# A change to a kernel

A Trainium2 kernel in raw Bass. Each change is traced through the code before it is run; then its result is given, and at the end why.

## The inputs

From the reference program:

~~~python
kernel_name = 'mk_adj_ffn_d2_adj_r2_b71f40'
~~~

The reference program's inputs, by name, type and shape:

~~~text
x: float32 [32, 256, 128]
adj: float32 [32, 256, 256]
L0_gnn_w_se: float32 [3, 128]
L0_gnn_b_se: float32 [3]
L0_gnn_conv1_w: float32 [128, 128, 1]
L0_gnn_bn1_g: float32 [128]
L0_gnn_bn1_b: float32 [128]
L0_gnn_bn1_m: float32 [128]
L0_gnn_bn1_v: float32 [128]
L0_gnn_conv2_w: float32 [128, 128, 17]
L0_gnn_bn2_g: float32 [128]
L0_gnn_bn2_b: float32 [128]
L0_gnn_bn2_m: float32 [128]
L0_gnn_bn2_v: float32 [128]
L0_gnn_w_msg: float32 [128, 128]
L0_gnn_b_msg: float32 [128]
L0_gnn_w_ih: float32 [384, 256]
L0_gnn_b_ih: float32 [384]
L0_gnn_w_hh: float32 [384, 128]
L0_gnn_b_hh: float32 [384]
L0_ffn_W_in: float32 [128, 644]
L0_ffn_conv_w: float32 [384, 4]
L0_ffn_conv_b: float32 [384]
L0_ffn_dt_bias: float32 [4]
L0_ffn_A_log: float32 [4]
L0_ffn_D: float32 [4]
L0_ffn_norm_w: float32 [256]
L0_ffn_W_out: float32 [256, 128]
L0_ffn_W_lin: float32 [128, 128]
L0_ffn_b_lin: float32 [128]
L1_gnn_weight: float32 [128, 128]
L1_gnn_bias: float32 [128]
L1_ffn_router_w: float32 [8, 128]
L1_ffn_w1: float32 [8, 341, 128]
L1_ffn_w2: float32 [8, 128, 341]
L1_ffn_w3: float32 [8, 341, 128]
~~~

## The kernel

This version passes the check below. Parts that the changes do not touch are left out, as marked.

~~~python
from contextlib import ExitStack
import concourse.bass as bass
from concourse import mybir
F32 = mybir.dt.float32
F32R = mybir.dt.float32r
ACT = mybir.ActivationFunctionType
ALU = mybir.AluOpType
AX = mybir.AxisListType
P = 128
BS = 32
N = 256
T = 4
G = 2
S = T * P
STEPS = BS * N // S
NT = STEPS * T
EPS = 1e-5
class Step:
    def __init__(self, u, p, steps=STEPS, mod=2):
        self.u, self.p, self.t, self.steps, self.mod = u, p, mod * u + p, steps, mod
    def back(self, lag):
        q = self.p - lag
        return Step(self.u + q // self.mod, q % self.mod, self.steps, self.mod)
    def live(self):
        return not isinstance(self.t, int) or 0 <= self.t < self.steps
def run_steps(eng, body, lags, steps=STEPS, mod=2):
    head = lags // mod + 1
    for t in range(mod * head):
        body(Step(t // mod, t % mod, steps, mod))
    with eng.Fori(head, steps // mod) as u:
        for p in range(mod):
            body(Step(u, p, steps, mod))
    for t in range(steps, steps + lags):
        body(Step(t // mod, t % mod, steps, mod))
def need(eng, sem, count):
    if isinstance(count, int) and count <= 0:
        return
    eng.wait_ge(sem, count)
def hold(eng, sem, count):
    need(eng, sem, count)
    if not isinstance(count, int):
        eng.nop(nofuse=True)
class Pair:
    def __init__(self, hi, lo):
        self.hi, self.lo = hi, lo
    def __getitem__(self, k):
        return Pair(self.hi[k], self.lo[k])
def product(pe, out, lhsT, rhs, start, stop):
    pe.matmul(out, lhsT.hi, rhs.hi, start=start, stop=False)
    pe.matmul(out, lhsT.hi, rhs.lo, start=False, stop=False)
    return pe.matmul(out, lhsT.lo, rhs.hi, start=False, stop=stop)
class Phase:
    def __init__(self, nc, ctx, name):
        self.nc, self.ctx, self.name, self.sems = nc, ctx, name, []
        ctx.callback(self.clear)
    def clear(self):
        self.nc.clear_and_free_semaphores(self.sems)
        self.nc.all_engine_barrier()
    def sb(self, name, shape, dt=F32):
        return self.ctx.enter_context(self.nc.sbuf_tensor(self.name + name, shape, dt))
    def pair(self, name, shape):
        return Pair(self.sb(name + "_hi", shape, F32R), self.sb(name + "_lo", shape, F32R))
    def psum(self, name, shape):
        return self.ctx.enter_context(self.nc.psum_tensor(self.name + name, shape, F32))
    def sem(self, name):
        self.sems.append(self.nc.alloc_semaphore(name=self.name + name))
        return self.sems[-1]
def column(v):
    return v.rearrange("(p a) -> p a", a=1)
def spread(v, parts=P):
    return bass.AP(v.tensor, v.offset, [[0, parts]] + list(v.ap))
def layer_norm_stats(dve, X, s, stats, mv, stats_done, mv_done):
    for j in range(T):
        dve.bn_stats(stats[:, s.p, j, :], X[:, s.t * T + j, :]).then_inc(stats_done, 1)
    for j in range(T):
        hold(dve, stats_done, T * s.t + j + 1)
        dve.bn_aggr(mv[:, s.p, j, :], stats[:, s.p, j, :]).then_inc(mv_done, 1)
def layer_norm_rstd(pool, s, mv, veps, minus_half, rstd, mv_done, veps_done, rstd_done, xn_ready):
    need(pool, xn_ready, T * (s.t - 1))
    hold(pool, mv_done, T * (s.t + 1))
    pool.tensor_scalar(veps[:, s.p], mv[:, s.p, :, 1], EPS, None, ALU.add).then_inc(veps_done, 1)
    need(pool, veps_done, s.t + 1)
    pool.tensor_tensor(rstd[:, s.p], veps[:, s.p], minus_half[:], ALU.pow).then_inc(rstd_done, 1)
def layer_norm_apply(dve, X, s, xn, mv, rstd, rstd_done, xn_ready):
    need(dve, rstd_done, s.t + 1)
    for j in range(T):
        dve.tensor_scalar(xn[:, j, :], X[:, s.t * T + j, :], mv[:, s.p, j, 0:1], rstd[:, s.p, j:j + 1], ALU.subtract, ALU.mult).then_inc(xn_ready, 1)
def gnn_phase(nc, x_dram, adjT_dram, adj_dram, w, X, norm, eye):
    TAPS = 17
    EVEN, ODD = (TAPS + 1) // 2, TAPS // 2
    PAD = TAPS // 2
    M = N // 2
    MS = M + EVEN - 1
    MP = MS + 2
    INNER = slice(PAD // 2, PAD // 2 + M)
    ME = M + 2
    L0, R0, KD = 0, 32, 27
    with ExitStack() as ctx:
# ... lines 99 to 110 left out
        vecs = sb("vecs", [P, 14])
        BN = {"g1": 0, "b1": 1, "m1": 2, "v1": 3, "g2": 4, "b2": 5, "m2": 6, "v2": 7}
        B_IH, B_HH = 8, 11
# ... lines 114 to 142 left out
        E = sb("E", [P, G, 2, N])
        Am = sb("Am", [P, G, 2, N])
        A = pair("A", [P, G, 2, N])
# ... lines 146 to 187 left out
        dist_done, exp_done, masked, A_split = (sem(s) for s in ("dist_done", "exp_done", "masked", "A_split"))
# ... lines 189 to 193 left out
        back_done, x_updated = sem("back_done"), sem("x_updated")
# ... lines 195 to 201 left out
        def _(sp):
            def body(s):
                if s.live():
                    hold(sp, mv_done, T * (s.t - 1))
                    sp.dma_start(X[:, bass.ts(s.t, T), :], x_dram[bass.ts(s.t, T)].rearrange("t p d -> p t d")).then_inc(x_in[s.p], 16)
                    if isinstance(s.t, int) and s.t == 0:
                        sp.dma_start(vecs[:], w["gnn_vecs"]).then_inc(vecs_in, 16)
                        sp.dma_start(lr_cols[:], w["lr_const"]).then_inc(consts, 16)
                        sp.dma_start(eye[:], w["eye"]).then_inc(eye_in, 16)
# ... lines 211 to 218 left out
        def _(pool):
# ... lines 220 to 236 left out
            pool.tensor_tensor(scales[:, 2:4], b_cols, tmp2[:, 0:2], ALU.subtract).then_inc(bn_ready, 1)
            pool.tensor_tensor(scales[:, 4:6], vecs[:, B_IH:B_IH + 2], vecs[:, B_HH:B_HH + 2], ALU.add).then_inc(bn_ready, 1)
            pool.tensor_scalar(scales[:, 6:7], vecs[:, B_HH + 2:B_HH + 3], 0.5, None, ALU.mult).then_inc(bn_ready, 1)
            pool.wait_ge(bn_ready, 10)
            pool.tensor_scalar(scales[:, 4:6], scales[:, 4:6], 0.5, None, ALU.mult).then_inc(bn_ready, 1)
# ... lines 242 to 269 left out
        def _(act):
# ... lines 271 to 273 left out
            def high_part(k):
                act.wait_ge(w_in[k], 16)
                act.activation(weights[k][0].hi[:], stages[k][:], ACT.Copy).then_inc(w_hi, 1)
            for k in range(FIRST):
                high_part(k)
            act.wait_ge(consts, 16)
            def body(s):
                b = s.back(1)
                if b.live():
                    act.wait_ge(conv2_done, 2 * b.t + 1)
                    need(act, conv_summed, 3 * b.t)
                    act.activation(Bo[:], p_Bo, ACT.Copy).then_inc(Bo_ready, 1)
                    act.wait_ge(nmp_done, b.t + 1)
                    act.activation(nm.hi[:], p_nmp[:], ACT.Copy).then_inc(nmp_hi, 1)
                if s.live():
                    act.wait_ge(xT_done, s.t + 1)
                    need(act, n_done, s.t - 1)
                    need(act, d_ready, s.t - 1)
                    act.activation(xs.hi[:, s.p], p_xT[:], ACT.Copy).then_inc(x_hi_f, 1)
                    act.activation(xf[:, s.p], p_xT[:], ACT.Copy).then_inc(x_hi_f, 1)
                    if isinstance(s.t, int) and s.t == 0:
                        high_part(CONV2)
# ... lines 296 to 300 left out
                if b.live():
                    act.wait_ge(ghn_done, b.t + 1)
                    need(act, rg_ready, b.t)
                    act.activation(gh[:], p_n[:], ACT.Identity, bias=scales[:, 6:7], scale=0.5).then_inc(gh_ready, 1)
                if s.live():
                    act.wait_ge(lr_done, s.t + 1)
# ... lines 307 to 315 left out
                    for h in (h1f, h1.hi):
                        act.activation(h[:, :, :, INNER], p1, ACT.Relu, bias=scales[:, 2:3], scale=scales[:, 0:1]).then_inc(h1_hi_f, 1)
                    if isinstance(s.t, int) and s.t == 0:
                        act.wait_ge(sums_ready, 2)
                        act.activation(conv2s.hi[:], tap_sums[:], ACT.Copy).then_inc(w_hi, 1)
                        high_part(CONV2 + 2)
                    act.wait_ge(msg_biased, s.t + 1)
# ... lines 323 to 326 left out
                    need(act, left_ready, s.t)
                    act.activation(q_hi[:], q[:], ACT.Copy).then_inc(q_hi_ready, 1)
                    act.wait_ge(hs_ready, s.t + 1)
                    need(act, hs_split, s.t)
                    act.activation(hs.hi[:], hsf[:], ACT.Copy).then_inc(hs_hi, 1)
                    act.wait_ge(left_ready, s.t + 1)
                    need(act, dist_done, s.t)
                    act.activation(right[:], left[R0:R0 + KD, :].bitcast(F32), ACT.Copy).then_inc(right_ready, 1)
                if b.live():
                    act.wait_ge(r_done, b.t + 1)
                    need(act, rg_ready, b.t)
                    act.activation(tr[:], p_r[:], ACT.Tanh, bias=scales[:, 4:5], scale=0.5).then_inc(tr_ready, 1)
                    act.wait_ge(z_done, b.t + 1)
                    need(act, g_ready, b.t)
                    act.activation(tz[:], p_z[:], ACT.Tanh, bias=scales[:, 5:6], scale=0.5).then_inc(tz_ready, 1)
                    act.wait_ge(u_ready, b.t + 1)
                    need(act, hT_ready, b.t)
                    act.activation(tn[:], n_arg[:], ACT.Tanh, bias=vecs[:, B_IH + 2:B_IH + 3]).then_inc(tn_ready, 1)
                if s.live():
                    act.wait_ge(dist_done, s.t + 1)
# ... lines 347 to 349 left out
                    for j in range(T):
                        need(act, deg_done, T * s.t + j - 1)
                        act.activation(summed[:, j % 2], adj[:, s.p, j], ACT.Copy, accum_out=norm[:, 0, bass.ds(s.t * T + j, 1)]).then_inc(deg_done, 1)
            run_steps(act, body, 1)
        @block.vector
        def _(dve):
            def body(s):
# ... lines 357 to 369 left out
                if b.live():
                    dve.wait_ge(exp_done, b.t + 1)
                    dve.wait_ge(adj_in[b.p], 16 * (b.u + 1))
                    dve.tensor_tensor(Am[:], E[:], adjT[:, b.p], ALU.mult).then_inc(masked, 1)
                    dve.wait_ge(masked, b.t + 1)
                    need(dve, nmp_done, b.t)
                    dve.tensor_copy(A.hi[:], Am[:]).then_inc(A_split, 1)
# ... lines 377 to 410 left out
                if c.live():
                    dve.wait_ge(back_done, c.t + 1)
                    xt = X[:, bass.ts(c.t, T), :].rearrange("p t d -> p (t d)")
                    dve.tensor_tensor(xt, xt, p_back, ALU.add).then_inc(x_updated, 1)
                if a.live():
                    dve.wait_ge(msg_done, a.t + 1)
# ... lines 417 to 436 left out
                if b.live():
# ... lines 438 to 440 left out
                    if c.live():
                        dve.wait_ge(x_updated, c.t + 1)
                        need(dve, next_norm, c.t)
                    dve.scalar_tensor_tensor(out=v[:], in0=tr[:], scalar=1.0, in1=gh[:], op0=ALU.add, op1=ALU.mult).then_inc(rg_ready, 1)
                if c.live():
                    if not b.live():
                        dve.wait_ge(x_updated, c.t + 1)
                        need(dve, next_norm, c.t)
                    for j in range(T):
# ... lines 450 to 466 left out
        def _(pe):
            pe.wait_ge(eye_in, 16)
            def body(s):
                b, c = s.back(1), s.back(2)
                if isinstance(b.t, int) and b.t == 0:
                    pe.wait_ge(w_split_rest, len(weights) - FIRST + 1)
                if b.live():
                    pe.wait_ge(h1_split, b.t + 1)
# ... lines 475 to 506 left out
                if b.live():
                    need(pe, u_ready, b.t)
                    need(pe, tz_ready, b.t)
                    xb = xs[:, b.p]
                    product(pe, p_n[:], w_hh[:, 2 * P:3 * P], xb, True, True).then_inc(ghn_done, 1)
                    product(pe, p_r[:], w_hh[:, 0:P], xb, True, False)
                    product(pe, p_z[:], w_hh[:, P:2 * P], xb, True, False)
                if s.live():
# ... lines 515 to 519 left out
                    need(pe, nmp_split, s.t)
                    product(pe, p_lr[0:64, :], w_lr[:, :], xb, True, True).then_inc(lr_done, 1)
                    product(pe, p_conv1[:], conv1[:, :], xb, True, True).then_inc(conv1_done, 1)
                    need(pe, v_ready, 2 * s.t)
                    for j in range(T):
                        last = product(pe, p_msg[:, j * P:(j + 1) * P], xb[:, j * P:(j + 1) * P], w_msg[:, :], True, True)
                    last.then_inc(msg_done, 1)
                if b.live():
                    pe.wait_ge(xc_split, b.t + 1)
                    pe.wait_ge(nmp_split, b.t + 1)
                    for k, (bank, done) in enumerate(((p_r, r_done), (p_z, z_done), (p_n, n_done))):
                        if bank is p_n:
                            pe.wait_ge(gh_ready, b.t + 1)
                        product(pe, bank[:], w_ih[:, k * P:(k + 1) * P], xc[:, :], bank is p_n, False)
                        product(pe, bank[:], w_ih[:, (3 + k) * P:(4 + k) * P], nm[:, :], False, True).then_inc(done, 1)
                if s.live():
                    pe.wait_ge(right_ready, s.t + 1)
# ... lines 537 to 544 left out
HEADS = 4
HD = 64
DI = HEADS * HD
DS = 64
XBC = DI + 2 * DS
TAPS = 4
DT, NEG_CUM = 0, 1
def mamba_weights(nc, ctx, w):
    shapes = {
        "w_in": ([P, DI + XBC], w["W_in_zx"]),
        "w_outT": ([P, DI], w["W_outT"]),
        "w_lin": ([P, P], w["W_lin"]),
        "vecs": ([P, 3 * TAPS + 3 + 2], w["mamba_vecs"]),
        "D": ([P, 2], w["D"]),
        "never": ([P, P], w["never"]),
        "b_lin": ([P, P], spread(w["b_lin"])),
    }
    return {name: (ctx.enter_context(nc.sbuf_tensor("m_" + name, shape, F32)), src) for name, (shape, src) in shapes.items()}
def mamba_phase(nc, w, next_weights, X, XT, table, norm, inv, cum_dram, eye):
    SILU, DEC, W_LAG, Y_LAG, GATED, OUT = 1, 1, 2, 2, 3, 4
    NB = 3 * P
    SEQ_ROWS = P - HEADS
    EARLY = STEPS - 3
    with ExitStack() as ctx:
        ph = Phase(nc, ctx, "m_")
        sb, sem = ph.sb, ph.sem
        w_in, w_outT, w_lin, vecs, D, never, b_lin = (next_weights[name][0] for name in ("w_in", "w_outT", "w_lin", "vecs", "D", "never", "b_lin"))
        w_dt = sb("w_dt", [P, SEQ_ROWS + P])
        per_row = sb("per_row", [P, 2])
        A_pos = sb("A_pos", [P, 1])
        ones_row = sb("ones_row", [P, N])
        dt_, dA, cum_ = (sb(s, [P, N]) for s in ("dt", "dA", "cum_rows"))
        w_out = sb("w_out", [P, 2, P])
        minus_half, ones, eps = sb("minus_half", [P, T]), sb("ones", [P, 1]), sb("eps", [P, 1])
        cum = sb("cum", [P, 2, HEADS, S])
        late = sb("late", [P, 2, HEADS, G, P])
# ... lines 581 to 586 left out
        W = sb("W", [P, 2, G, HEADS, NB])
# ... lines 588 to 596 left out
        p_zY = ph.psum("p_zY", [P, 2, S])
        p_hG = ph.psum("p_hG", [P, 2, S])
        p_o = ph.psum("p_o", [P, S])
        p_xh = p_hG[:].rearrange("p a b -> p (a b)").rearrange("p (t d) -> p t d", t=T)
        p_ss = p_zY[:, 0, 0:T]
        p_xT = [p_hG[:, 0], p_hG[:, 1], p_zY[:, 0]]
        p_w2 = p_zY[:, 1, 0:2 * P].rearrange("p (k d) -> p k d", k=2)
        p_dt = p_o[:, 0:N]
        p_turned = [bank.rearrange("p (c d) -> p c d", c=2) for bank in (p_hG[:, 0, 0:N], p_o[:, N:2 * N])]
        names = ("cleared rows_in next_loaded eps_ready ones_ready logs_done rough_done chain inv_ready xn_ready xT_done XT_ready dt_done A_ready "
                 "abs_ready e_ready l_ready u_ready dt_ready dA_ready cum_ready turned_done table_ready written "
                 "consts w2_done w2_ready x_done first_tap taps z_done zs_ready xs_ready B_ready C_ready xh_done xdt_ready G_done "
                 "masked dec_ready W_ready Y_done y2_ready sq_ready sqs_ready ss_done ms_ready rs_ready out_done biased x_updated skip_ready")
        q = {s: sem(s) for s in names.split()}
        cum_in = [sem(f"cum_in{p}") for p in range(2)]
        block = ctx.enter_context(nc.Block())
        END = STEPS + OUT
        def live(s):
            return 0 <= s < STEPS
        @block.sync
        def _(sp):
            sp.dma_start(per_row[:], w["dt_rows"]).then_inc(q["rows_in"], 16)
            sp.wait_ge(q["cleared"], 1)
            sp.dma_start(w_dt[:, SEQ_ROWS:P], w["W_dt"]).then_inc(q["rows_in"], 16)
            for dst, src in next_weights.values():
                sp.dma_start(dst[:], src).then_inc(q["next_loaded"], 16)
            sp.wait_ge(q["cum_ready"], 1)
            sp.dma_start(cum_dram.rearrange("h (j l) -> j h l", l=N), cum_[:]).then_inc(q["written"], 16)
            sp.wait_ge(q["next_loaded"], 16 * len(next_weights))
            sp.wait_ge(q["written"], 16)
            for s in range(STEPS):
                need(sp, q["dec_ready"], 16 * (s - 1))
                sp.dma_start(cum[:, s % 2], cum_dram[:, s * S:(s + 1) * S].partition_broadcast(P)).then_inc(cum_in[s % 2], 16)
        @block.gpsimd
        def _(pool):
# ... lines 632 to 636 left out
            pool.wait_ge(q["consts"], 2)
            pool.wait_ge(q["next_loaded"], 16 * len(next_weights))
            pool.wait_ge(q["xn_ready"], NT)
            bb = b_lin[:].rearrange("p (a d) -> p a d", a=1).broadcast_to([P, 2, P])
            for i in range(END):
                s, o = i, i - OUT
                if live(o):
                    pool.wait_ge(q["sq_ready"], o + 1)
                    need(pool, q["ss_done"], o)
                    pool.tensor_tensor(sqs[:], sq[:, 0], sq[:, 1], ALU.add).then_inc(q["sqs_ready"], 1)
                if live(s):
                    pool.wait_ge(cum_in[s % 2], 16 * (s // 2 + 1))
                    rows = cum[:, s % 2].rearrange("p h (g b l) -> p h g b l", g=G, b=2)
                    for b in range(2):
                        out = rows[:, :, :, b] if b == 0 else late[:, s % 2]
                        pool.tensor_tensor(out, rows[:, :, :, b], never[:].rearrange("p (a b l) -> p a b l", a=1, b=1).broadcast_to([P, HEADS, G, P]), ALU.add).then_inc(q["masked"], 1)
                    for half in range(2):
                        xt = X[:, s * T + 2 * half:s * T + 2 * half + 2, :]
                        pool.tensor_tensor(xt, xt, bb, ALU.add).then_inc(q["biased"], 1)
                if live(o):
                    need(pool, q["x_updated"], T * (o - 1))
                    pool.wait_ge(q["ms_ready"], o + 1)
                    pool.tensor_tensor(rs[:, o % 2], ms[:, o % 2], minus_half[:], ALU.pow).then_inc(q["rs_ready"], 1)
        @block.scalar
        def _(act):
            act.preload_act_table_set("natural_log_exp_and_others")
            act.wait_ge(q["eps_ready"], 1)
            act.activation(logs[:], norm[:, 0:3:2], ACT.Ln, bias=eps[:, 0:1]).then_inc(q["logs_done"], 1)
            act.wait_ge(q["logs_done"], 1)
            act.activation(rough[:], logs[:], ACT.Exp, scale=-0.5).then_inc(q["rough_done"], 1)
            act.wait_ge(q["rows_in"], 16 * 2)
            act.activation(A_pos[:], per_row[:, 1:2], ACT.Exp).then_inc(q["A_ready"], 1)
            def first_taps(s):
                for k in range(3):
                    act.wait_ge(q["x_done"], 3 * s + k + 1)
                    last_tap = k * TAPS + TAPS - 1
                    act.activation(c_[:, s % 2, k], p_x[:, k].rearrange("p (g n) -> p g n", g=G), ACT.Identity, scale=vecs[:, last_tap:last_tap + 1],
                                   bias=vecs[:, 3 * TAPS + k:3 * TAPS + k + 1]).then_inc(q["first_tap"], 1)
            for s in range(STEPS):
                act.wait_ge(q["xT_done"], s + 1)
                act.activation(XT[:, s * S:(s + 1) * S], p_xT[s % 3], ACT.Copy).then_inc(q["XT_ready"], 1)
                if s == EARLY + 1:
                    first_taps(0)
            act.wait_ge(q["w2_done"], 1)
            for k in range(2):
                act.activation(w_out[:, k, :], p_w2[:, k], ACT.Copy, scale=vecs[:, 15 + k:16 + k]).then_inc(q["w2_ready"], 1)
            act.wait_ge(q["dt_done"], 1)
            act.activation(absu[:], p_dt, ACT.Abs, bias=per_row[:, 0:1]).then_inc(q["abs_ready"], 1)
            act.wait_ge(q["abs_ready"], 1)
            act.activation(e_[:], absu[:], ACT.Exp, scale=-1.0).then_inc(q["e_ready"], 1)
            act.wait_ge(q["e_ready"], 1)
            act.activation(l_[:], e_[:], ACT.Ln, bias=1.0).then_inc(q["l_ready"], 1)
            pieces = table[:].rearrange("p (j c) k h -> p k c j h", c=2)
            act.wait_ge(q["turned_done"], 1)
            for c in range(2):
                act.activation(pieces[:, DT, c], p_turned[DT][:, c].rearrange("p (j h) -> p j h", h=HEADS), ACT.Copy).then_inc(q["table_ready"], 1)
            act.preload_act_table(ACT.Silu)
            for i in range(END):
                s, d, y, o = i, i - DEC, i - GATED, i - OUT
                if live(d):
                    cc = c_[:, d % 2].rearrange("p k g n -> p k (g n)")
                    act.wait_ge(q["taps"], 9 * (d + 1))
                    need(act, q["Y_done"], d - 2)
                    need(act, q["xh_done"], d - 2)
                    act.activation(xs[:, d % 3], cc[:, 0:2], ACT.Silu).then_inc(q["xs_ready"], 1)
# ... lines 702 to 709 left out
                    need(act, q["y2_ready"], s - 2)
                    act.activation(zs[:, s % 3], p_zY[:], ACT.Silu).then_inc(q["zs_ready"], 1)
                if live(o):
                    act.wait_ge(q["ss_done"], o + 1)
                    need(act, q["rs_ready"], o - 1)
                    act.activation(ms[:, o % 2], p_ss, ACT.Identity, scale=1.0 / DI, bias=eps[:, 0:1]).then_inc(q["ms_ready"], 1)
                if d == 0:
                    act.wait_ge(q["turned_done"], 2)
                    for c in range(2):
                        act.activation(pieces[:, NEG_CUM, c], p_turned[NEG_CUM][:, c].rearrange("p (j h) -> p j h", h=HEADS), ACT.Copy, scale=-1.0).then_inc(q["table_ready"], 1)
                if live(d):
                    act.wait_ge(q["table_ready"], 4)
                    act.wait_ge(q["masked"], 2 * (d + 1))
                    need(act, q["W_ready"], 2 * d)
                    for g in range(G):
                        for h in range(HEADS):
                            rows = cum[:, d % 2, h, g * N:(g + 1) * N], late[:, d % 2, h, g]
                            for lo, hi, b in ((0, N, 0), (N, NB, 1)):
                                act.activation(dec[:, g, h, lo:hi], rows[b], ACT.Exp,
                                               bias=table[:, d * T + 2 * g + b, NEG_CUM, h:h + 1]).then_inc(q["dec_ready"], 1)
                if live(y):
                    need(act, q["sqs_ready"], y)
                    act.wait_ge(q["y2_ready"], y + 1)
                    act.activation(sq[:], y2[:, y % 2], ACT.Square).then_inc(q["sq_ready"], 1)
        @block.vector
        def _(dve):
# ... lines 736 to 743 left out
            for s in range(STEPS):
                need(dve, q["xT_done"], s - 2)
                for j in range(T):
                    t = s * T + j
                    dve.tensor_scalar(xn[:, s % 3, j, :], X[:, t, :], norm[:, 1, t:t + 1], inv[:, 1, t:t + 1], ALU.subtract, ALU.mult).then_inc(q["xn_ready"], 1)
            def later_taps(s):
                for tap in range(TAPS - 1):
                    shift = TAPS - 1 - tap
                    for k in range(3):
                        if tap == 0:
                            dve.wait_ge(q["first_tap"], 3 * s + k + 1)
                        else:
                            dve.wait_ge(q["taps"], 9 * s + 3 * (tap - 1) + k + 1)
                        out = c_[:, s % 2, k, :, shift:]
                        x = p_x[:, k].rearrange("p (g n) -> p g n", g=G)[:, :, 0:N - shift]
                        dve.scalar_tensor_tensor(out=out, in0=x, scalar=vecs[:, k * TAPS + tap:k * TAPS + tap + 1], in1=out, op0=ALU.mult, op1=ALU.add).then_inc(q["taps"], 1)
            dve.wait_ge(q["next_loaded"], 16 * len(next_weights))
            for k in range(2):
                dve.tensor_scalar(skip[:, k], eye[:], D[:, k:k + 1], None, ALU.mult).then_inc(q["skip_ready"], 1)
            later_taps(0)
            dve.wait_ge(q["abs_ready"], 1)
            dve.tensor_scalar(u_[:], p_dt, per_row[:, 0:1], 0.0, ALU.add, ALU.max).then_inc(q["u_ready"], 1)
            dve.wait_ge(q["u_ready"], 1)
            dve.wait_ge(q["l_ready"], 1)
            dve.tensor_tensor(dt_[:], u_[:], l_[:], ALU.add).then_inc(q["dt_ready"], 1)
            dve.wait_ge(q["dt_ready"], 1)
            dve.wait_ge(q["A_ready"], 1)
            dve.tensor_scalar(dA[:], dt_[:], A_pos[:, 0:1], -1.0, ALU.mult, ALU.mult).then_inc(q["dA_ready"], 1)
            dve.wait_ge(q["dA_ready"], 1)
            dve.wait_ge(q["ones_ready"], 1)
            dve.tensor_tensor_scan(out=cum_[:], data0=ones_row[:], data1=dA[:], initial=0.0, op0=ALU.mult, op1=ALU.add).then_inc(q["cum_ready"], 1)
            for i in range(END):
                s, d, v, y, o = i, i - DEC, i - W_LAG, i - GATED, i - OUT
                if live(y):
                    dve.wait_ge(q["Y_done"], y + 1)
                    dve.wait_ge(q["zs_ready"], y + 1)
                    need(dve, q["out_done"], y - 1)
                    need(dve, q["sq_ready"], y - 1)
                    dve.tensor_tensor(y2[:, y % 2], p_zY[:], zs[:, y % 3], ALU.mult).then_inc(q["y2_ready"], 1)
                if live(v):
                    dve.wait_ge(q["dec_ready"], 16 * (v + 1))
                    dve.wait_ge(q["G_done"], v + 1)
                    need(dve, q["Y_done"], v - 1)
                    for g in range(G):
                        gm = p_hG[:, g, 0:NB].rearrange("p (a n) -> p a n", a=1).broadcast_to([P, HEADS, NB])
                        dve.tensor_tensor(W[:, v % 2, g], dec[:, g], gm, ALU.mult).then_inc(q["W_ready"], 1)
                if live(d):
                    dve.wait_ge(q["table_ready"], 2)
                    dve.wait_ge(q["xh_done"], d + 1)
                    need(dve, q["Y_done"], d - 1)
                    dt = table[:, d * T:(d + 1) * T, DT].rearrange("p t (h a) -> p t h a", a=1).broadcast_to([P, T, HEADS, HD])
                    dve.tensor_tensor(xdt[:, d % 2].rearrange("p t (h e) -> p t h e", h=HEADS), p_xh.rearrange("p t (h e) -> p t h e", h=HEADS), dt, ALU.mult).then_inc(q["xdt_ready"], 1)
                if live(s) and s:
                    later_taps(s)
                if live(o):
                    dve.wait_ge(q["rs_ready"], o + 1)
                    dve.wait_ge(q["biased"], 2 * (o + 1))
                    dve.wait_ge(q["out_done"], o + 1)
                    for j in range(T):
                        xt = X[:, o * T + j, :]
                        dve.scalar_tensor_tensor(out=xt, in0=p_o[:, j * P:(j + 1) * P], scalar=rs[:, o % 2, j:j + 1], in1=xt,
                                                 op0=ALU.mult, op1=ALU.add).then_inc(q["x_updated"], 1)
        @block.tensor
        def _(pe):
            def x_product(s):
                xT = XT[:, s * S:(s + 1) * S]
                for k in range(3):
                    pe.matmul(p_x[:, k], w_in[:, DI + k * P:DI + (k + 1) * P], xT, start=True, stop=True).then_inc(q["x_done"], 1)
            for i in range(STEPS + 1):
                s, b = i, i - 1
                if live(s):
                    pe.wait_ge(q["xn_ready"], T * (s + 1))
                    need(pe, q["XT_ready"], s - 2)
                    for j in range(T):
                        last = pe.transpose(p_xT[s % 3][:, j * P:(j + 1) * P], xn[:, s % 3, j, :], eye[:])
                    last.then_inc(q["xT_done"], 1)
                if live(b):
                    if b == 0:
                        pe.wait_ge(q["rows_in"], 16 * 2)
                    pe.wait_ge(q["XT_ready"], b + 1)
                    for g in range(G):
                        j = b * G + g
                        last = pe.matmul(p_dt, w_dt[:, SEQ_ROWS - HEADS * j:SEQ_ROWS - HEADS * j + P], XT[:, j * N:(j + 1) * N], start=j == 0, stop=j == BS - 1)
                if i == EARLY:
                    pe.wait_ge(q["next_loaded"], 16 * len(next_weights))
                    x_product(0)
                    for k in range(2):
                        last = pe.matmul(p_w2[:, k], w_outT[:, k * P:(k + 1) * P], w_lin[:], start=True, stop=True)
                    last.then_inc(q["w2_done"], 1)
            last.then_inc(q["dt_done"], 1)
            pe.wait_ge(q["w2_ready"], 2)
            pe.wait_ge(q["XT_ready"], STEPS)
            for k in range(2):
                last = pe.matmul(p_zY[:, k], w_in[:, k * P:(k + 1) * P], XT[:, 0:S], start=True, stop=True)
            last.then_inc(q["z_done"], 1)
            def turn(src, k):
                for c in range(2):
                    last = pe.transpose(p_turned[k][:, c], src[:, c * P:(c + 1) * P], eye[:])
                last.then_inc(q["turned_done"], 1)
            pe.wait_ge(q["dt_ready"], 1)
            turn(dt_, DT)
            pe.wait_ge(q["consts"], 2)
            for i in range(END):
# ... lines 847 to 860 left out
                if live(o):
                    need(pe, q["x_updated"], T * o)
                    pe.wait_ge(q["y2_ready"], o + 1)
                    for j in range(T):
                        for k in range(2):
                            last = pe.matmul(p_o[:, j * P:(j + 1) * P], y2[:, o % 2, k, j * P:(j + 1) * P], w_out[:, k, :], start=k == 0, stop=k == 1)
                    last.then_inc(q["out_done"], 1)
                    pe.wait_ge(q["zs_ready"], min(s + 1, STEPS))
                    need(pe, q["y2_ready"], min(s - 2, STEPS))
                    pe.wait_ge(q["sqs_ready"], o + 1)
                    for j in range(T):
                        last = pe.matmul(p_ss[:, j:j + 1], sqs[:, j * P:(j + 1) * P], ones[:], start=True, stop=True)
                    last.then_inc(q["ss_done"], 1)
                if live(d):
                    if d == 0:
# ... lines 876 to 882 left out
                if live(v):
                    pe.wait_ge(q["zs_ready"], min(s + 1, STEPS))
                    need(pe, q["y2_ready"], v)
                    if live(o):
                        pe.wait_ge(q["ms_ready"], o + 1)
                    pe.wait_ge(q["W_ready"], 2 * (v + 1))
                    pe.wait_ge(q["xdt_ready"], v + 1)
                    pe.wait_ge(q["xs_ready"], v + 1)
                    pe.wait_ge(q["skip_ready"], 2)
                    for g in range(G):
                        for h in range(HEADS):
# ... lines 894 to 898 left out
                            last = pe.matmul(p_zY[p0:p0 + HD, k, l0 + P:l0 + N], xdt[:, v % 2, 2 * g + 1, hs], W[:, v % 2, g, h, N:NB], start=False, stop=True)
                    last.then_inc(q["Y_done"], 1)
                if live(d):
                    pe.wait_ge(q["xdt_ready"], d + 1)
# ... lines 903 to 911 left out
EX = 8
TOPK = 2
H = 341
HP = H + 1
CH = [(0, P), (P, P), (2 * P, H - 2 * P)]
PASS = NT + EX
RUN = PASS - 1
SLOTS = TOPK * RUN
REGION = PASS * P
QUAD = 4
SPARE = PASS - NT
ROWS = EX * REGION + SPARE * P
NOWHERE = 1 << 20
RES, XN, ROW = 0, P + 4, 2 * P + 4
HOME, GATE = (P, P + 2), (P + 1, P + 3)
def expert_weights(nc, ctx):
    def pair(name, shape):
        return Pair(*(ctx.enter_context(nc.sbuf_tensor(f"{name}_{part}", shape, F32R)) for part in ("hi", "lo")))
    w2 = ctx.enter_context(nc.sbuf_tensor("w2", [P, len(CH), EX, P], F32))
    return pair("w1", [P, EX, HP]), pair("w3", [P, EX, HP]), w2
def dispatch_phase(nc, w, X, dinv, rows, source, words, filled, pad_at, nothing, experts, adjT_dram, sorted_dram, eye):
    ADJ = 5
    XS, AGG, OUT = 1, 2, 3
    NORM2 = OUT + 1
    TURN2, COPY2, LOG, TAKE = OUT + 2, OUT + 3, OUT + 3, OUT + 4
    GROUP = 2
    TG = GROUP * T
    PICK, DEST = TAKE, TAKE + 1
    SETS = STEPS + OUT
    KE = TOPK * EX
    END = STEPS + DEST + 1
    w1, w3, w2 = experts
    with ExitStack() as ctx:
# ... lines 945 to 948 left out
        before, ones = sb("before", [P, P]), sb("ones", [P, P])
# ... lines 950 to 959 left out
        scale, shift = sb("scale", [P, 2, 2, T]), sb("shift", [P, 2, 2, T])
# ... lines 961 to 991 left out
        W_STEP = (4, 6)
        def live(s):
            return 0 <= s < STEPS
        def live_set(v):
            return 0 <= v < SETS
        def group(s):
            n, half = divmod(s, GROUP)
            return (n, half) if live(s) else (None, None)
        def pad_run(eng, experts_):
            for e in experts_:
                at = eng.value_load(pad_at[0:1, e:e + 1], min_val=0, max_val=EX * REGION - P)
                eng.dma_start(sorted_dram[0][bass.ds(at, P)], nothing[:]).then_inc(q["padded"], 16)
        @block.sync
        def _(sp):
            def load(i):
                sp.dma_start(adjT[:, i % ADJ], adjT_dram[i * G:(i + 1) * G].rearrange("g (a m) n -> m g a n", m=P)).then_inc(adjT_in[i % ADJ], 16)
# ... lines 1008 to 1029 left out
            pad_run(sp, range(0, EX, 2))
            sp.wait_ge(w_loaded[2], 16 * len(CH))
            sp.wait_ge(q["padded"], 16 * (TOPK + EX))
        @block.gpsimd
        def _(pool):
# ... lines 1035 to 1040 left out
            pool.wait_ge(q["tokens_in"], 1)
            pool.tensor_copy(rows[:, :, HOME[1]].bitcast(I32), token_i[:]).then_inc(q["tokens_in"], 1)
            pool.wait_ge(q["nothing_ready"], 1)
            pool.memset(nothing[:, HOME[0]:HOME[1] + 1:HOME[1] - HOME[0]].bitcast(I32), NOWHERE).then_inc(q["nothing_ready"], 1)
            pool.wait_ge(q["bias_in"], 16)
            bb = bias[:].rearrange("p (a d) -> p a d", a=1).broadcast_to([P, T, P])
            for i in range(END + 1):
                s = i - XS
                if live(s):
                    pool.wait_ge(q["xs_ready"], T * (s + 1))
                    xt = X[:, s * T:(s + 1) * T, :]
                    pool.tensor_tensor(xt, xt, bb, ALU.add).then_inc(q["biased"], 1)
                if i == 2:
                    for part_ in (w1.hi, w1.lo, w3.hi, w3.lo):
# ... lines 1055 to 1077 left out
        def _(act):
            act.preload_act_table_set("natural_log_exp_and_others")
            act.wait_ge(q["early"], 3)
            for i in range(END):
                v, s, a, c, e, f = i - 1, i - XS, i - AGG, i - NORM2, i - COPY2, i - TAKE
                if live_set(v):
                    act.wait_ge(q["mv_done"], T * min(v + 1, STEPS))
                    need(act, q["mv2_done"], T * (v - OUT + 1))
                    need(act, q["rough_done"], v)
                    act.activation(logs[:], mv[:, v % 2, :, :, 1], ACT.Ln, bias=eps[:, 0:1]).then_inc(q["logs_done"], 1)
                    act.wait_ge(q["logs_done"], v + 1)
                    need(act, q["scale_ready"], 2 * v)
                    act.activation(rough[:], logs[:], ACT.Exp, scale=-0.5).then_inc(q["rough_done"], 1)
                if live(e):
                    need(act, q["log_done"], e - 1)
                    act.wait_ge(q["xT2_done"], e + 1)
                    act.activation(xT2[:, e % 2], p_xT2[:], ACT.Copy).then_inc(q["xT2_ready"], 1)
                if live(f):
                    n, half = group(f)
                    need(act, q["dest_ready"], 2 * (n - 1))
                    act.wait_ge(q["log_done"], f + 1)
                    act.activation(logits[:, n % 2, half * T:(half + 1) * T], p_log[:], ACT.Copy).then_inc(q["log_ready"], 1)
                if live(s):
                    need(act, q["agg_done"], s - 1)
                    act.wait_ge(q["shift_ready"], s + 1)
                    for j in range(T):
                        act.activation(xs[:, s % 2, j], X[:, s * T + j], ACT.Identity, bias=shift[:, s % 2, 0, j:j + 1], scale=scale[:, s % 2, 0, j:j + 1]).then_inc(q["xs_ready"], 1)
                if i in W_STEP:
                    n = W_STEP.index(i)
                    act.wait_ge(w_loaded[n], 16)
                    act.wait_ge(q["w_hi"], 4)
                    act.activation(weights[n][1].hi[:, :, 0:H], raw[n], ACT.Copy).then_inc(q["w_hi"], 1)
                if live(a):
                    need(act, q["out_done"], a - 1)
                    act.wait_ge(q["agg_done"], a + 1)
                    act.activation(aggT[:, a % 2], p_agg[a % 2][:], ACT.Copy).then_inc(q["aggT_ready"], 1)
                if live(c):
                    u = c + OUT
                    act.wait_ge(q["shift_ready"], u + 1)
                    for j in range(T):
                        t = c * T + j
                        act.activation(rows[:, t, XN:XN + P], rows[:, t, RES:RES + P], ACT.Identity, bias=shift[:, u % 2, 1, j:j + 1], scale=scale[:, u % 2, 1, j:j + 1]).then_inc(q["xn2_ready"], 1)
                n, half = group(i - PICK)
                if n is not None and half == GROUP - 1:
# ... lines 1122 to 1129 left out
        def _(dve):
            count_ = [0]
            def then(ins):
                count_[0] += 1
                ins.then_inc(q["chain"], 1)
                dve.wait_ge(q["chain"], count_[0])
            def statistics(x_of, s, i, st, k, st_done, m_done):
                for j in range(T):
                    dve.bn_stats(st[:, s % 2, j, :], x_of(s * T + j)).then_inc(st_done, 1)
                for j in range(T):
                    dve.wait_ge(st_done, T * s + j + 1)
                    dve.bn_aggr(mv[:, i % 2, k, j, :], st[:, s % 2, j, :]).then_inc(m_done, 1)
            def wide(v):
                return v.rearrange("p (t a) -> p t a", a=1).broadcast_to(full)
            revw = rev[:].rearrange("p (a e) -> p a e", a=1).broadcast_to(full)
            dve.wait_ge(q["early"], 2)
            for i in range(END):
# ... lines 1147 to 1152 left out
                if live_set(v):
# ... lines 1154 to 1157 left out
                    need(dve, q["xn2_ready"], T * (v - 2 - OUT + 1))
                    dve.scalar_tensor_tensor(out=scale[:, v % 2], in0=vrr[:], scalar=1.5, in1=rough[:], op0=ALU.add, op1=ALU.mult).then_inc(q["scale_ready"], 1)
                    dve.wait_ge(q["scale_ready"], 2 * v + 1)
                    mine = dinv[:, min(v, STEPS - 1) * T:(min(v, STEPS - 1) + 1) * T]
                    dve.tensor_tensor(scale[:, v % 2, 0], scale[:, v % 2, 0], mine, ALU.mult).then_inc(q["scale_ready"], 1)
                    dve.wait_ge(q["scale_ready"], 2 * (v + 1))
                    dve.scalar_tensor_tensor(out=shift[:, v % 2], in0=mv[:, v % 2, 0:2, :, 0], scalar=-1.0, in1=scale[:, v % 2], op0=ALU.mult, op1=ALU.mult).then_inc(q["shift_ready"], 1)
                if live(u):
                    dve.wait_ge(q["biased"], u + 1)
                    dve.wait_ge(q["out_done"], u + 1)
                    for j in range(T):
                        t = u * T + j
# ... lines 1170 to 1199 left out
                if n is not None and half == GROUP - 1:
# ... lines 1201 to 1206 left out
                    then(dve.reciprocal(gate[:], den[:]))
                    dve.tensor_copy(rows[:, tt, GATE[0]], gate[:]).then_inc(q["gates_ready"], 1)
                    dve.tensor_tensor(rows[:, tt, GATE[1]], gate[:], e2[:], ALU.mult).then_inc(q["gates_ready"], 1)
                    dve.wait_ge(q["ranked"], n + 1)
                    then(dve.tensor_tensor(where[:], p_rank[:, :, 0:TG], hot[:, p, :, 1:TG + 1], ALU.mult))
# ... lines 1212 to 1224 left out
            def per_expert(v):
                return v.rearrange("p (a e) -> p a e", a=1).broadcast_to(by_slot)
# ... lines 1227 to 1278 left out
def expert_phase(nc, source, words, filled, pad_at, nothing, experts, sorted_dram, out_dram, eye):
    XG, D3 = 12, 3
    TURN, TURN_G, DOWN = 2, 2, 4
    DRAIN = TURN + DOWN
    TICKS = SLOTS + (TOPK - 1) * DRAIN
# ... lines 1284 to 1299 left out
        def live(t):
            return 0 <= t < TICKS and t % (RUN + DRAIN) < RUN
        def upto(t):
            return sum(live(v) for v in range(t + 1))
        def turns(t):
            return sum(live(v + TURN) or live(v - TURN_G) for v in range(-TURN, t + 1))
        def slot(t):
            o = upto(t) - 1
            return o // RUN, o % RUN, o % XG, o // XG
        def sends(p, slots):
            return len(range(p, slots, XG))
# ... lines 1311 to 1333 left out
        def _(pool):
            for t in filter(live, range(TICKS)):
                k, _u, b, _n = slot(t)
                pool.wait_ge(q["y_ready"], upto(t))
                home = bass.IndirectOffsetOnAxis(ap=xg[:, b, HOME[k]:HOME[k] + 1].bitcast(I32), axis=0)
                if k:
                    sent = pool.indirect_dma_start(out_dram, home, xg[:, b, RES:RES + P], None, bounds_check=NT * P - 1, oob_is_err=False)
                else:
                    sent = pool.indirect_dma_start(sorted_dram[1], home, xg[:, b], None, bounds_check=ROWS - 1, oob_is_err=False)
                sent.then_inc(scattered[b], 16)
            for p in range(XG):
                pool.wait_ge(scattered[p], 16 * sends(p, SLOTS))
# ... lines 1346 to 1389 left out
            def expert_of(word, t):
                k, u, _b, _n = slot(t)
                if u % QUAD == 0:
                    pe.reg_load(word, words[0:1, k, u // QUAD:u // QUAD + 1])
                return pe.snap((pe.snap(word) // EX ** (u % QUAD)) % EX, min_val=0, max_val=EX - 1)
# ... lines 1395 to 1424 left out
def build(nc, ins, out_dram, scratch):
    with ExitStack() as ctx:
        X = ctx.enter_context(nc.sbuf_tensor("x_tokens", [P, NT, P], F32))
        eye = ctx.enter_context(nc.sbuf_tensor("eye", [P, P], F32))
        norm = ctx.enter_context(nc.sbuf_tensor("norm", [P, 3, NT], F32))
        inv = ctx.enter_context(nc.sbuf_tensor("inv", [P, 2, NT], F32))
        x_dram = ins["x"].rearrange("b (t p) d -> (b t) p d", p=P)
        gnn_phase(nc, x_dram, ins["adjT"], ins["adj"], ins, X, norm, eye)
        with ExitStack() as table_ctx:
            XT = table_ctx.enter_context(nc.sbuf_tensor("xT_all", [P, NT * P], F32))
            table = table_ctx.enter_context(nc.sbuf_tensor("table", [P, NT, 2, HEADS], F32))
            weights = mamba_weights(nc, table_ctx, ins)
            mamba_phase(nc, ins, weights, X, XT, table, norm, inv, scratch["cum"], eye)
        pad_at = ctx.enter_context(nc.sbuf_tensor("pad_at", [P, TOPK * EX], I32))
        nothing = ctx.enter_context(nc.sbuf_tensor("nothing", [P, ROW], F32))
        source = ctx.enter_context(nc.sbuf_tensor("source", [P, TOPK, PASS], I32))
        words = ctx.enter_context(nc.sbuf_tensor("words", [P, TOPK, PASS // QUAD], I32))
        filled = ctx.enter_context(nc.sbuf_tensor("filled", [P, 1], I32))
        rows = ctx.enter_context(nc.sbuf_tensor("rows", [P, NT, ROW], F32))
# ... lines 1444 to 1447 left out
def kernel(x, adj, L0_gnn_w_se, L0_gnn_b_se, L0_gnn_conv1_w, L0_gnn_bn1_g, L0_gnn_bn1_b, L0_gnn_bn1_m, L0_gnn_bn1_v,
# ... lines 1449 to 1455 left out
    def lay(a, *order):
        a = np.asarray(a)
        return np.ascontiguousarray(a.transpose(*order) if order else a)
# ... lines 1459 to 1467 left out
    arrays = {
# ... lines 1469 to 1482 left out
        "bases": np.tile(np.arange(EX, dtype=np.float32) * REGION, TOPK),
        "restart": np.tile(np.array([0.0] + [1.0] * 8, np.float32), TOPK * EX),
        "gcn_w": lay(L1_gnn_weight), "gcn_b": lay(L1_gnn_bias),
        "W_in_zx": lay(np.asarray(L0_ffn_W_in)[:, :DI + XBC]), "W_dt": lay(np.asarray(L0_ffn_W_in)[:, DI + XBC:]),
        "dt_rows": np.tile(np.stack([np.asarray(L0_ffn_dt_bias), np.asarray(L0_ffn_A_log)], axis=1), (BS, 1)), "D": lay(np.repeat(np.asarray(L0_ffn_D), HD).reshape(2, P), 1, 0), "b_lin": lay(L0_ffn_b_lin),
# ... lines 1488 to 1493 left out
    ins = {name: nc.dram_tensor(f"in_{name}", a.shape, F32, kind="ExternalInput").ap() for name, a in arrays.items()}
    out = nc.dram_tensor("out", (BS, N, P), F32, kind="ExternalOutput").ap()
    scratch = {"cum": nc.dram_tensor("cum_scratch", (HEADS, BS * N), F32, kind="Internal").ap(),
               "sorted0": nc.dram_tensor("sorted0_scratch", (ROWS, ROW), F32, kind="Internal").ap(),
               "sorted1": nc.dram_tensor("sorted1_scratch", (ROWS, ROW), F32, kind="Internal").ap()}
# ... lines 1499 to 1502 left out
~~~

## The check

Each version is built for the chip and then run in the instruction-level simulator with its race detector on. The run must end, and the outputs must be finite and agree with the reference within bounds. A version can fail by a data race, a semaphore race, a deadlock, NaN or inf, wrong values, a read of memory that it has not written, or a refusal by the build. The simulator fills memory that was never written with NaN and refuses most reads of bytes that still belong to an earlier tile.

## Change 1, to the kernel above

~~~diff
--- before.py
+++ after.py
@@ -564,7 +564,6 @@
     SILU, DEC, W_LAG, Y_LAG, GATED, OUT = 1, 1, 2, 2, 3, 4
     NB = 3 * P
     SEQ_ROWS = P - HEADS
-    EARLY = STEPS - 3
     with ExitStack() as ctx:
         ph = Phase(nc, ctx, "m_")
         sb, sem = ph.sb, ph.sem
@@ -606,7 +605,7 @@
         names = ("cleared rows_in next_loaded eps_ready ones_ready logs_done rough_done chain inv_ready xn_ready xT_done XT_ready dt_done A_ready "
                  "abs_ready e_ready l_ready u_ready dt_ready dA_ready cum_ready turned_done table_ready written "
                  "consts w2_done w2_ready x_done first_tap taps z_done zs_ready xs_ready B_ready C_ready xh_done xdt_ready G_done "
-                 "masked dec_ready W_ready Y_done y2_ready sq_ready sqs_ready ss_done ms_ready rs_ready out_done biased x_updated skip_ready")
+                 "masked first_late dec_ready W_ready Y_done y2_ready sq_ready sqs_ready ss_done ms_ready rs_ready out_done biased x_updated skip_ready")
         q = {s: sem(s) for s in names.split()}
         cum_in = [sem(f"cum_in{p}") for p in range(2)]
         block = ctx.enter_context(nc.Block())
@@ -647,7 +646,7 @@
                 if live(s):
                     pool.wait_ge(cum_in[s % 2], 16 * (s // 2 + 1))
                     rows = cum[:, s % 2].rearrange("p h (g b l) -> p h g b l", g=G, b=2)
-                    for b in range(2):
+                    for b in range(2 if s else 1):
                         out = rows[:, :, :, b] if b == 0 else late[:, s % 2]
                         pool.tensor_tensor(out, rows[:, :, :, b], never[:].rearrange("p (a b l) -> p a b l", a=1, b=1).broadcast_to([P, HEADS, G, P]), ALU.add).then_inc(q["masked"], 1)
                     for half in range(2):
@@ -675,17 +674,17 @@
             for s in range(STEPS):
                 act.wait_ge(q["xT_done"], s + 1)
                 act.activation(XT[:, s * S:(s + 1) * S], p_xT[s % 3], ACT.Copy).then_inc(q["XT_ready"], 1)
-                if s == EARLY + 1:
-                    first_taps(0)
-            act.wait_ge(q["w2_done"], 1)
-            for k in range(2):
-                act.activation(w_out[:, k, :], p_w2[:, k], ACT.Copy, scale=vecs[:, 15 + k:16 + k]).then_inc(q["w2_ready"], 1)
             act.wait_ge(q["dt_done"], 1)
             act.activation(absu[:], p_dt, ACT.Abs, bias=per_row[:, 0:1]).then_inc(q["abs_ready"], 1)
             act.wait_ge(q["abs_ready"], 1)
             act.activation(e_[:], absu[:], ACT.Exp, scale=-1.0).then_inc(q["e_ready"], 1)
             act.wait_ge(q["e_ready"], 1)
             act.activation(l_[:], e_[:], ACT.Ln, bias=1.0).then_inc(q["l_ready"], 1)
+            act.wait_ge(q["next_loaded"], 16 * len(next_weights))
+            first_taps(0)
+            act.wait_ge(q["w2_done"], 1)
+            for k in range(2):
+                act.activation(w_out[:, k, :], p_w2[:, k], ACT.Copy, scale=vecs[:, 15 + k:16 + k]).then_inc(q["w2_ready"], 1)
             pieces = table[:].rearrange("p (j c) k h -> p k c j h", c=2)
             act.wait_ge(q["turned_done"], 1)
             for c in range(2):
@@ -719,7 +718,8 @@
                         act.activation(pieces[:, NEG_CUM, c], p_turned[NEG_CUM][:, c].rearrange("p (j h) -> p j h", h=HEADS), ACT.Copy, scale=-1.0).then_inc(q["table_ready"], 1)
                 if live(d):
                     act.wait_ge(q["table_ready"], 4)
-                    act.wait_ge(q["masked"], 2 * (d + 1))
+                    act.wait_ge(q["masked"], 2 * d + 1)
+                    act.wait_ge(q["first_late"], 1)
                     need(act, q["W_ready"], 2 * d)
                     for g in range(G):
                         for h in range(HEADS):
@@ -760,7 +760,6 @@
             dve.wait_ge(q["next_loaded"], 16 * len(next_weights))
             for k in range(2):
                 dve.tensor_scalar(skip[:, k], eye[:], D[:, k:k + 1], None, ALU.mult).then_inc(q["skip_ready"], 1)
-            later_taps(0)
             dve.wait_ge(q["abs_ready"], 1)
             dve.tensor_scalar(u_[:], p_dt, per_row[:, 0:1], 0.0, ALU.add, ALU.max).then_inc(q["u_ready"], 1)
             dve.wait_ge(q["u_ready"], 1)
@@ -772,6 +771,7 @@
             dve.wait_ge(q["dA_ready"], 1)
             dve.wait_ge(q["ones_ready"], 1)
             dve.tensor_tensor_scan(out=cum_[:], data0=ones_row[:], data1=dA[:], initial=0.0, op0=ALU.mult, op1=ALU.add).then_inc(q["cum_ready"], 1)
+            later_taps(0)
             for i in range(END):
                 s, d, v, y, o = i, i - DEC, i - W_LAG, i - GATED, i - OUT
                 if live(y):
@@ -793,6 +793,10 @@
                     need(dve, q["Y_done"], d - 1)
                     dt = table[:, d * T:(d + 1) * T, DT].rearrange("p t (h a) -> p t h a", a=1).broadcast_to([P, T, HEADS, HD])
                     dve.tensor_tensor(xdt[:, d % 2].rearrange("p t (h e) -> p t h e", h=HEADS), p_xh.rearrange("p t (h e) -> p t h e", h=HEADS), dt, ALU.mult).then_inc(q["xdt_ready"], 1)
+                if d == 0:
+                    dve.wait_ge(cum_in[0], 16)
+                    rows = cum[:, 0].rearrange("p h (g b l) -> p h g b l", g=G, b=2)
+                    dve.tensor_tensor(late[:, 0], rows[:, :, :, 1], never[:].rearrange("p (a b l) -> p a b l", a=1, b=1).broadcast_to([P, HEADS, G, P]), ALU.add).then_inc(q["first_late"], 1)
                 if live(s) and s:
                     later_taps(s)
                 if live(o):
@@ -824,13 +828,12 @@
                     for g in range(G):
                         j = b * G + g
                         last = pe.matmul(p_dt, w_dt[:, SEQ_ROWS - HEADS * j:SEQ_ROWS - HEADS * j + P], XT[:, j * N:(j + 1) * N], start=j == 0, stop=j == BS - 1)
-                if i == EARLY:
-                    pe.wait_ge(q["next_loaded"], 16 * len(next_weights))
-                    x_product(0)
-                    for k in range(2):
-                        last = pe.matmul(p_w2[:, k], w_outT[:, k * P:(k + 1) * P], w_lin[:], start=True, stop=True)
-                    last.then_inc(q["w2_done"], 1)
             last.then_inc(q["dt_done"], 1)
+            pe.wait_ge(q["next_loaded"], 16 * len(next_weights))
+            x_product(0)
+            for k in range(2):
+                last = pe.matmul(p_w2[:, k], w_outT[:, k * P:(k + 1) * P], w_lin[:], start=True, stop=True)
+            last.then_inc(q["w2_done"], 1)
             pe.wait_ge(q["w2_ready"], 2)
             pe.wait_ge(q["XT_ready"], STEPS)
             for k in range(2):
~~~

### Trace

1. Hunks in order.
 - `EARLY` is removed.
 - The semaphore `first_late` is added to `names`.
 - Pool's masking loop becomes `range(2 if s else 1)`, so at s=0 it no longer writes `late[:, 0]` and raises `masked` once.
 - On the scalar engine, `first_taps(0)` (banks of `p_x`, `c_`) and the `w_out` copies (`p_w2`) move behind `l_`, with a new wait on `next_loaded`.
 - The `dec` wait becomes `masked >= 2 * d + 1` plus `first_late >= 1`.
 - On the vector engine, `later_taps(0)` moves behind the scan, and at d == 0 a `tensor_tensor` writes `late[:, 0]`.
 - On PE, `x_product(0)` and the `p_w2` matmuls move behind `dt_done`.

2. `EARLY`: does a printed use remain? Its three uses were the definition, ACT's `if s == EARLY + 1` and PE's `if i == EARLY`, and the diff deletes all of them. The engine functions left partly out run after these prologues, and the diff, made against the whole file, shows no other use.

3. `masked` counts. Pool gives 1 at s=0, 3 after s=1, 5 after s=2, and 2*15+1 = 31 after s=15 (STEPS = 32*256/512 = 16). ACT waits for 1 at d=0, 3 at d=1, 17 at d=8, 31 at d=15. At d=0 the one increment is the b=0 mask, in place on `cum[:, 0]`; the b=1 part is covered by `first_late`. At d=1 the count 3 needs both parts of s=1. The counts match on every trip, and only Pool raises this semaphore.

4. The new vector instruction, shapes and legality. `rows[:, :, :, 1]` is [128, 4, 2, 128] of `cum[:, 0]`, `late[:, 0]` is [128, 4, 2, 128], and `never` is broadcast to the same shape. All are fp32 in SBUF with three free dims. The tensors span 128 partitions, so both SBUF inputs start at partition 0 in one quadrant, and the Vector page's hang between differing quadrants does not arise. Sharing a read port with Pool costs time only.

5. Who writes the bytes it reads? `cum[:, 0]` arrives by SP's DMA for s=0, and the vector engine waits `cum_in[0] >= 16`. That is the full increment of one DMA. Can the s=2 DMA on the same semaphore fill the count early? SP issues it only after `need(sp, q["dec_ready"], 16 * (s - 1))`, that is 16, which needs all 2*4*2 = 16 `dec` activations of d=0, which themselves wait on `first_late`. So the second DMA cannot be in flight, and neither can it overwrite `cum[:, 0]` under the vector read. `never` is covered by the vector engine's earlier full `next_loaded` wait of 112.

6. Concurrent accesses to `cum[:, 0]`. Pool writes b=0 columns (0..127 of each 256) in place while the vector engine reads b=1 columns (128..255). The byte ranges are disjoint. ACT reads whole rows of `cum` only after `masked >= 1`, and two reads of b=1 do not conflict.

7. `late[:, 0]` is next written by Pool at s=2, behind `cum_in[0] >= 32`. That DMA follows `dec_ready >= 16`, so ACT's reads at d=0 are over and the vector write came before those. For other trips `late[:, 1]` is untouched by the vector engine. Both orders hold.

8. Could `first_late` deadlock? At i=1 the vector engine passes `table_ready >= 2` (ACT's DT copies before the loop) and `xh_done >= 1`, writes `xdt`, then reaches the new op. ACT at i=1 issues `xs`, `zs` and the NEG_CUM copies before it waits on `first_late`. Does PE's xh need anything ACT does after that wait? Only `dec` and later work follow, and their printed consumer is the vector engine's W at i=2. PE's xh lines are partly in 876-882, left out; the printed PE code gives no use of `dec_ready`. `later_taps(1)` comes after the new op, needing `first_tap` 4 to 6, which no step before it needs. SP's s=0 DMA needs `cum_ready`, already raised by the scan. No printed cycle.

9. PE prologue. At i=16 the last p_dt matmul (j=31) has been issued and `last` refers to it, so `dt_done` is attached to the right instruction. It waited `XT_ready >= 16`, hence `XT[:, 0:512]` is ready for `x_product(0)`. `next_loaded` is waited before the weights are read. `p_x` is a separate PSUM tensor with one 2 KiB bank per k.

10. `p_w2` lies in `p_zY[:, 1]`, while `p_xT[2]` is `p_zY[:, 0]`, another bank and already drained. The z matmuls that overwrite both banks come after `w2_ready >= 2`. Two `start=True` groups in `p_w2` use disjoint columns and do not accumulate, so the clearing of bits described by the PSUM page of the Trainium skill does no harm.

11. Wait chain of the prologue. PE raises `dt_done`, does x and w2, and stops at `w2_ready`. ACT does abs, e, l, then `next_loaded`, then `first_taps(0)` on `x_done` 1..3, then w2 copies. The vector engine does u, dt, dA and scan from `abs_ready`, `l_ready`, `A_ready`, then `later_taps(0)` on `first_tap` 1..3. PE then passes `dt_ready` and turns. Everything waits on earlier work, so this part ends.

12. PSUM conflicts in the new order. During the vector read of `p_dt` (bank `p_o`), PE writes `p_x` and `p_zY`, and ACT has left `p_o` by `abs_ready`. In the taps, the vector engine reads `p_x[:, k]` only after ACT's `first_tap` k+1, so ACT is on a later bank. PE's turn of `dt_` goes to `p_hG[:, 0]`, whose last reader was ended by `XT_ready` 16.

13. A lost implicit order: formerly `dt_ready` told PE that `later_taps(0)` was over. Now PE may enter its loop while the vector engine still reads `p_x`. Is `x_product(1)` guarded by `taps`? The line is in 847-860, left out. For each later s a guard on `taps` is needed anyway, since `dt_ready` says nothing about `later_taps(1)`; a guard counted by s would cover s=1 with 9. This is the one residual doubt.

14. Consumers of `c_` for step 0: ACT waits `taps >= 9 * (d + 1)` = 9 before `xs`, so the later position of the taps is seen. `vecs` for `first_taps` and `w_out` is now covered by ACT's own `next_loaded` wait. The scalar-engine functions used there are Identity and Copy, which the ScalarE page lists as filler in every table set.

15. Weighing: no printed line yields a fault. The riskiest new access is the vector read of `cum[:, 0]` with the write of `late[:, 0]`; `dve.wait_ge(q...)`'s counterpart `dve.wait_ge(cum_in[0], 16)` closes its input side, and `act.wait_ge(q["first_late"], 1)` with SP's `dec_ready` wait closes its output side. The remaining risk is the unseen guard of step 13. The forecast is a pass.

Verdict before the run: it passes the check (chance of passing: 88 in 100).

### Result

The version passed the check. It also gave the right result on a Trainium2 chip.

## Why change 1 passed

A near version failed with a semaphore race:

~~~text
SemaphoreRace: Activation (I-2808) waits for semaphore $138 m_masked >= 2, which can be met by Pool (I-2557) (incremented it to 1), Pool (I-2561) (incremented it to 2) and also by Pool (I-2557) (incremented it to 1), DVE (I-3564) (incremented it to 4): on hardware the wait may pass after either.
~~~

From that version to this one:

~~~diff
--- before.py
+++ after.py
@@ -606,5 +606,5 @@
                  "abs_ready e_ready l_ready u_ready dt_ready dA_ready cum_ready turned_done table_ready written "
                  "consts w2_done w2_ready x_done first_tap taps z_done zs_ready xs_ready B_ready C_ready xh_done xdt_ready G_done "
-                 "masked dec_ready W_ready Y_done y2_ready sq_ready sqs_ready ss_done ms_ready rs_ready out_done biased x_updated skip_ready")
+                 "masked first_late dec_ready W_ready Y_done y2_ready sq_ready sqs_ready ss_done ms_ready rs_ready out_done biased x_updated skip_ready")
         q = {s: sem(s) for s in names.split()}
         cum_in = [sem(f"cum_in{p}") for p in range(2)]
@@ -719,5 +719,6 @@
                 if live(d):
                     act.wait_ge(q["table_ready"], 4)
-                    act.wait_ge(q["masked"], 2 * (d + 1))
+                    act.wait_ge(q["masked"], 2 * d + 1)
+                    act.wait_ge(q["first_late"], 1)
                     need(act, q["W_ready"], 2 * d)
                     for g in range(G):
@@ -796,5 +797,5 @@
                     dve.wait_ge(cum_in[0], 16)
                     rows = cum[:, 0].rearrange("p h (g b l) -> p h g b l", g=G, b=2)
-                    dve.tensor_tensor(late[:, 0], rows[:, :, :, 1], never[:].rearrange("p (a b l) -> p a b l", a=1, b=1).broadcast_to([P, HEADS, G, P]), ALU.add).then_inc(q["masked"], 1)
+                    dve.tensor_tensor(late[:, 0], rows[:, :, :, 1], never[:].rearrange("p (a b l) -> p a b l", a=1, b=1).broadcast_to([P, HEADS, G, P]), ALU.add).then_inc(q["first_late"], 1)
                 if live(s) and s:
                     later_taps(s)
~~~

The easy place to break is the split of the masking for s=0. Pool's `range(2 if s else 1)` leaves `late[:, 0]` to the vector engine, so two engines now prepare what ACT's first `dec` reads.

In the near version the vector op raised `masked` too, and ACT waited `2 * (d + 1)`, which is 2 at d=0. Pool raises `masked` to 1 at s=0, and nothing makes it wait for the vector op before s=1, whose two ops raise it to 2 and 3. The message names this: Pool (I-2557) to 1 and Pool (I-2561) to 2, or Pool (I-2557) to 1 and DVE (I-3564), which came fourth in that run. On the first path ACT could read `late[:, 0]` before it is written. The rule behind the message, where every increment is 1 as on `masked`: an increment that a wait does not count must be ordered after the wait or after the increments that it counts, and Pool's at s=1 is ordered after neither the wait nor the vector op's increment.

Here `.then_inc(q["first_late"], 1)` gives the vector op its own count, and in the printed lines only Pool raises `masked`: 1, 3, 5, up to 31. ACT's `2 * d + 1` asks for exactly these, and `act.wait_ge(q["first_late"], 1)` covers the other half.

The buffers are held as well: SP's s=2 reload of `cum[:, 0]` needs `dec_ready` 16, which comes only after `first_late`, and Pool's s=2 write of `late[:, 0]` follows that reload.

The trace in hindsight. The forecast was right. Step 3 decided it, with the counts 1, 3, 17 and 31 recounted and a single engine raising `masked`; steps 5 and 7 close the buffer reuse.

Step 2 is false in "The engine functions left partly out run after these prologues": lines 632 to 636 and 736 to 743 stand at the head of Pool's and the vector engine's functions. The diff does not help there either, since it omits unchanged lines away from its hunks. Its closing of `EARLY` therefore rested partly on a guess; the build and run settle it.

Step 9's "one 2 KiB bank per k" rests on a declaration of `p_x` that is not printed. Step 8 names the vector engine's W as the printed consumer of `dec_ready`, but SP's `need(sp, q["dec_ready"], 16 * (s - 1))` is a second one, as step 5 says; it first blocks at s=2, after the loads that the new op needs, so the conclusion stands. Step 13 left the guard on `x_product(1)` open, since 847-860 are left out. The race detector found no race there, and separately the chip run gave the right result. The guard line itself remains unseen.

To carry over. When part of a counted job moves to a second engine, recount every wait on that semaphore and check whether the first engine's next-trip increments could stand in for the moved one; a separate semaphore for the moved op closed it here.
